# A change to a kernel

A Trainium2 kernel in raw Bass. Each change is traced through the code before it is run; then its result is given, and at the end why.

## The inputs

From the reference program:

~~~python
kernel_name = 'mk_xattn_seq_d1_seqx_r4_8c71c4'
~~~

The reference program's inputs, by name, type and shape:

~~~text
x: float32 [4, 512, 256]
ctx_1024: float32 [4, 1024, 256]
L0_xattn_sa_wq: float32 [256, 256]
L0_xattn_sa_bq: float32 [256]
L0_xattn_sa_wk: float32 [256, 256]
L0_xattn_sa_bk: float32 [256]
L0_xattn_sa_wv: float32 [256, 256]
L0_xattn_sa_bv: float32 [256]
L0_xattn_sa_wo: float32 [256, 256]
L0_xattn_sa_bo: float32 [256]
L0_xattn_ca_wq: float32 [256, 256]
L0_xattn_ca_bq: float32 [256]
L0_xattn_ca_wk: float32 [256, 256]
L0_xattn_ca_bk: float32 [256]
L0_xattn_ca_wv: float32 [256, 256]
L0_xattn_ca_bv: float32 [256]
L0_xattn_ca_wo: float32 [256, 256]
L0_xattn_ca_bo: float32 [256]
L0_xattn_ln1_g: float32 [256]
L0_xattn_ln1_b: float32 [256]
L0_xattn_ln2_g: float32 [256]
L0_xattn_ln2_b: float32 [256]
L0_xattn_ln3_g: float32 [256]
L0_xattn_ln3_b: float32 [256]
L0_xattn_router_w: float32 [256, 8]
L0_xattn_router_b: float32 [8]
L0_xattn_e_w1: float32 [8, 256, 1024]
L0_xattn_e_b1: float32 [8, 1024]
L0_xattn_e_w2: float32 [8, 1024, 256]
L0_xattn_e_b2: float32 [8, 256]
~~~

## The kernel

This version passes the check below. Parts that the changes do not touch are left out, as marked.

~~~python
import concourse.bass as bass
from concourse import mybir
from contextlib import ExitStack
F32 = mybir.dt.float32
BF16 = mybir.dt.bfloat16
I32 = mybir.dt.int32
U32 = mybir.dt.uint32
ACT = mybir.ActivationFunctionType
ALU = mybir.AluOpType
X = mybir.AxisListType.X
P = 128
B, S, SE, D = 4, 512, 1024, 256
H, HD = 16, 16
E, FF = 8, 1024
DC, FC = D // P, FF // P
QT, ET = S // P, SE // P
TT = B * QT
TOK = B * S
G = 4
UNITS = H // G
# ... lines 21 to 32 left out
CAP = TOK + P
ROW = D + 2
LAST_BATCH = TT - QT
# ... lines 36 to 40 left out
class Count:
    def __init__(self, per, ring=1):
        self.n, self.per, self.pad = 0, per, -per % ring
        self.taken = 0
        self.register, self.end = None, None
    def at(self, k=0):
        return self.n + k if self.register is None else self.register * (self.per + self.pad) + (self.n + k)
    def turns(self, of, amount, k=0):
        n = amount * (self.n // of + k)
        return n if self.register is None else self.register * (self.per // of * amount) + n
    def next(self):
        self.n += 1
        self.taken += 1
        if self.n == self.end:
            self.n += self.pad
            return 1 + self.pad
        return 1
    def enter(self, register):
        self.register, self.end = register, self.n + self.per
    def leave(self, runs):
        assert self.n == self.end + self.pad, (self.n, self.end, self.pad)
        self.n += (runs - 1) * (self.per + self.pad)
        self.register, self.end = None, None
def counted(ev):
# ... lines 65 to 75 stand in the diff
            ("stack", s) for s in range(SPLITS))
        per = {name: 0 for name in names}
        for ev in BODY:
            for name in counted(ev):
                per[name] += 1
        self.named = {name: Count(per[name], RING if name in ("v", "a") else 1) for name in names}
        self.v, self.a, self.step = self.named["v"], self.named["a"], self.named["step"]
        self.split, self.rows = self.named["split"], self.named["rows"]
        self.tile, self.pv = self.named["tile"], self.named["pv"]
        self.begun, self.unit = self.named["begun"], self.named["unit"]
        self.out, self.norm = self.named["out"], self.named["norm"]
        self.load_x, self.load_ctx, self.load_res = self.named["load_x"], self.named["load_ctx"], self.named["load_res"]
        self.stack = [self.named[("stack", s)] for s in range(SPLITS)]
        assert self.rows.per % AHEAD_ROWS == 0 and all(c.per % 2 == 0 for c in (self.split, self.tile, self.unit, self.pv))
    def do(self, step, ev, where):
        names = counted(ev)
        want = {name: self.named[name].taken + names.count(name) for name in names}
        step(ev, where)
        for name, n in want.items():
            while self.named[name].taken < n:
                self.named[name].next()
            assert self.named[name].taken == n, (ev, name)
# ... lines 98 to 102 left out
def walk(eng, c, step):
    for ev in START:
        c.do(step, ev, Where(None))
    with eng.Fori(0, LOOPED) as r:
        for x in c.named.values():
            x.enter(r)
        for ev in BODY:
            c.do(step, ev, Where(r))
    for x in c.named.values():
        x.leave(LOOPED)
    for ev in REST:
        c.do(step, ev, Where(None))
def max_steps(kind, u):
# ... lines 116 to 120 left out
    return tiles + [("max_parts", kind, u)]
def with_rows(items, after=2):
    out, due = [], []
    for it in items:
# ... lines 125 to 128 left out
        if it[0] == "max_parts":
            due.append((after, ("max_rows",) + it[1:]))
    return out + [e for _, e in due]
def score_steps(kind, u, kt):
    wide = 1 if kind or kt < 2 else 2 if kt == 2 else 4
    groups = [tuple(range(j, j + wide)) for j in range(0, G, wide)]
    return [("score", kind, u, kt, js, js == groups[-1]) for js in groups]
LEAD = 14
AHEAD = 6.0
def max_weight(ev):
    if ev[0] == "max_parts":
        return 2.0
    if ev[0] == "max_rows":
        return 0.5
    return 1.0 if ev[1] else 0.15 + len(ev[3]) * (ev[4] + 1) * P / 512
def attention_steps(units, pieces, maxima, held=3):
    seq = []
    weigh = None
    for n, (kind, u) in enumerate(units):
        turn = None
        for kt in range(ET if kind else QT):
            steps = score_steps(kind, u, kt)
            weight = (1.0 if kind else 1.0 - 0.2 * kt) * (4.0 / len(steps))
            for i, e in enumerate(steps):
                seq += [(x, 0) for x in pieces.get((n, kt, i), [])]
                seq.append((e, weight))
                if i == min(1, len(steps) - 1):
                    if turn and kt == 1:
                        seq.append((turn, 0))
                    if weigh:
                        seq += [(x, 0) for x in weigh]
                        if weigh[-1][0] == "o_out":
                            turn = ("o_turn",) + weigh[-1][1:]
            weigh = [("weigh", kind, u, kt)]
        weigh.append(("o_out", kind, u))
    own = maxima[:maxima.index(("max_rows", 1, 0))] if ("max_rows", 1, 0) in maxima else maxima
    t, starts = 0.0, []
    for e, x in seq:
        if e[0] == "score" and e[3] == 0 and e[4][0] == 0 and t > 0:
            starts.append((t, ("max_rows",) + e[1:3]))
        t += x
    cost = [max_weight(e) for e in maxima]
    upto = [sum(cost[:i + 1]) for i in range(len(cost))]
    due = [(max(s - AHEAD, 0.0), upto[maxima.index(e)]) for s, e in starts if e in own]
    due.append((t, upto[len(maxima) - held - 1]))
    out, now, cur, taken = [], 0.0, 0.0, 0
    for e, x in seq:
        if now > 0 and e[0] == "score" and e[3] == 0 and e[4][0] == 0 and ("max_rows",) + e[1:3] in own[taken:]:
            stop = taken + maxima[taken:].index(("max_rows",) + e[1:3]) + 1
            out += maxima[taken:stop]
            taken, cur = stop, max(cur, upto[stop - 1])
        out.append(e)
        rate = max((n - cur) / max(s - now, x, 1e-6) for s, n in due if n > cur or s == t)
        cur += max(rate, 0.0) * x
        now += x
        while taken < len(maxima) - held and upto[taken] <= cur + 1e-6:
            out.append(maxima[taken])
            taken += 1
    out += weigh + pieces.get("end", []) + maxima[taken:]
    return out + [("o_turn",) + weigh[-1][1:]]
SELF = [(0, u) for u in range(UNITS)]
CROSS = [(1, u) for u in range(UNITS)]
def fixed(b):
    return lambda r: b
SELF_IN = [("split", 0), ("split", 2), ("split", 1), ("split", 3), ("values", 0, 0), ("values", 0, 1)]
POS = {"q1": (0, 0, 0), "v3": (0, 1, 0), "att1": (0, 1, 0), "out1": (0, 2, 0), "stats1": (0, 2, 0), "k2": (0, 3, 0), "norm1": (0, 4, 0),
       "k3": (0, 5, 0), "turn1": (0, 6, 0), "route": (0, 7, 0), "bias": (2, 0, 0),
# ... lines 196 to 199 left out
def make_steps():
    first_max = with_rows([e for u in range(UNITS) for e in max_steps(0, u)])
    per_batch = [e for k, u in SELF + CROSS[1:] + CROSS[:1] for e in max_steps(k, u)]
    all_max = with_rows(max_steps(1, 0) + per_batch * (B - 1) + [e for u in range(1, UNITS) for e in max_steps(1, u)])
    per = len(per_batch) + len(SELF + CROSS)
    cut = len(max_steps(1, 0)) + 1 + LEAD
    start = [("load_x", fixed(0)), ("load_ctx", fixed(0)), ("load_res", fixed(0))] + SELF_IN + [("constants",), ("load_x", fixed(1))]
    early = len(max_steps(0, 0)) + 5
    start += first_max[:early] + [("rest_in",), ("add_bias",)]
    pieces = {(0, 1, 0): [("split", 4)], (0, 2, 0): [("split", 5)], (1, 0, 0): [("values", 1, 0)], (1, 2, 0): [("values", 1, 1)],
              (2, 0, 0): [("values", 1, 2)]}
# ... lines 211 to 219 stand in the diff
        def at(name):
            n, *rest = POS[name]
            return (n + (u1 if name in AFTER_SELF else 0), *rest)
# ... lines 223 to 236 stand in the diff
            put(*at("att0"), ("att_turn", 0))
            put(*at("out0"), ("out", 0))
            put(*at("stats0"), ("stats", 0), *loads["res"])
            put(*at("norm0"), ("norm", 0, s_tile, False))
            put(*at("turn0"), ("norm_turn", 0))
            put(*at("q0"), ("turned",), ("split", 8))
            put(*at("k0"), ("split", 4))
            put(*at("k1"), ("split", 5))
            if self_next:
                for name, e in (("s0", ("split", 0)), ("s2", ("split", 2)), ("s1", ("split", 1)), ("s3", ("split", 3)),
                                ("sv0", ("values", 0, 0)), ("sv1", ("values", 0, 1))):
                    put(*at(name), e)
            put(*at("v0"), ("values", 1, 0))
            put(*at("v1"), ("values", 1, 1))
            put(*at("v2"), ("values", 1, 2))
        else:
            put(0, 1, 2, ("split", 6))
            put(0, 2, 0, ("split", 7))
# ... lines 255 to 271 stand in the diff
def decoder_layer(nc, a, out):
    ctx = ExitStack()
    with ctx:
        def sb(name, shape, dt=F32):
            return ctx.enter_context(nc.sbuf_tensor(name, shape, dt))
        def sem(name):
            return ctx.enter_context(nc.semaphore(name))
        parts_dram = nc.dram_tensor("parts_scratch", (SPLITS, PARTS, P, S), BF16).ap()
        max_dram = nc.dram_tensor("max_scratch", (2, PARTS, G * S), BF16).ap()
        slots_dram = nc.dram_tensor("slots_in", (E * CAP, ROW), F32).ap()
        y_dram = nc.dram_tensor("token_out", (3 * TOK + P, D), F32).ap()
        x2_all = sb("x2_all", [P, TT, ROW])
        top_val = sb("top_val", [P, TT, 8])
# ... lines 285 to 288 left out
        token_i = sb("token_i", [P, TT], I32)
        big = [sb(f"stack_or_weights{i}", [P, 2, DC * FF]) for i in range(2)]
        w1 = [t[:, 0, :].rearrange("p (c n) -> p c n", c=DC) for t in big]
# ... lines 292 to 294 left out
        logits = sb("logits", [P, TT, E])
        ident = sb("ident", [P, P])
        ident_b = sb("ident_b", [P, P], BF16)
        ln_gb = sb("ln_gb", [P, 6, D])
        stats = sb("stats", [P, QT, 6])
# ... lines 300 to 303 left out
        v_bank = [ctx.enter_context(nc.psum_tensor(f"v_bank{i}", [P, 512], F32)) for i in range(RING)]
        a_bank = [ctx.enter_context(nc.psum_tensor(f"a_bank{i}", [P, 512], F32)) for i in range(RING)]
        o_bank = [ctx.enter_context(nc.psum_tensor(f"o_bank{i}", [P, 512], F32)) for i in range(2)]
# ... lines 307 to 311 left out
        route = sem("route")
# ... lines 313 to 326 left out
        o_out = sem("o_out")
# ... lines 328 to 337 left out
        def sba(name, shape, dt=F32):
            return att_ctx.enter_context(nc.sbuf_tensor(name, shape, dt))
        w = {n: sba("w_" + n, [P, DC, D]) for n in ("sa_wq", "sa_wk", "sa_wv", "sa_wo", "ca_wq", "ca_wk", "ca_wv", "ca_wo")}
        router_w = sba("w_router", [P, DC, E])
        bias = {n: sba("b_" + n, [P, DC]) for n in ("sa_bq", "sa_bk", "sa_bv", "ca_bq", "ca_bk", "ca_bv")}
# ... lines 343 to 345 left out
        xt = sba("xt", [P, DC, S])
        ctxt = sba("ctxt", [P, DC, SE])
        xres = sba("xres", [P, QT, D])
        parts = [sba(f"parts{i}", [P, PARTS, S], BF16) for i in range(2)]
        rest = [sba(f"rest{i}", [P, S]) for i in range(2)]
# ... lines 351 to 357 left out
        o_t = sba("o_t", [P, DC, S])
# ... lines 359 to 391 left out
        class Routing:
# ... lines 393 to 406 left out
            def choose(self, step):
# ... lines 408 to 411 left out
                step(vec.tensor_tensor(self.one_hot, self.idx_f.unsqueeze(3).to_broadcast([P, 2, n, E]),
                                       expert_no[:, :].unsqueeze(1).unsqueeze(1).to_broadcast([P, 2, n, E]), ALU.is_equal))
                step(vec.tensor_tensor(self.taken, self.one_hot[:, 0].rearrange("p t e -> p (t e)"),
                                       self.one_hot[:, 1].rearrange("p t e -> p (t e)"), ALU.add))
# ... lines 416 to 419 left out
            def place(self, step, bank):
# ... lines 421 to 423 left out
                step(vec.tensor_tensor_scan(out=self.running.rearrange("p e t -> p (e t)"), data0=self.segment.rearrange("p e t -> p (e t)"),
                                            data1=self.total.rearrange("p e t -> p (e t)"), initial=0.0, op0=ALU.mult, op1=ALU.add))
                step(vec.tensor_tensor(self.slot, self.running, self.total, ALU.subtract))
                step(vec.tensor_tensor(self.slot, self.slot, within, ALU.add))
                step(vec.tensor_tensor(self.slot, self.slot, expert_end[:, :].unsqueeze(2).to_broadcast([P, E, n]), ALU.add))
                step(vec.tensor_tensor(self.picked, self.one_hot, self.slot.rearrange("p e t -> p t e").unsqueeze(1).to_broadcast([P, 2, n, E]),
                                       ALU.mult),
                     vec.tensor_tensor(expert_end[:, :], expert_end[:, :], self.running[:, :, n - 1], ALU.add))
                step(vec.reduce_sum(self.slot_f, self.picked, X))
                vec.tensor_copy(x2_all[:, self.t0:self.t0 + n, D + 1], self.idx_f[:, 0, :]).then_inc(slots_ready, 1)
# ... lines 434 to 437 left out
        def _(sp):
# ... lines 439 to 446 left out
            for i, n in enumerate(("sa_bo", "ca_bo")):
                sp.dma_start(out_b[:, i, :], a[n].rearrange("(o n) -> o n", o=1).to_broadcast([P, D])).then_inc(const_in, 16)
            for i, n in enumerate(("ln1_g", "ln1_b", "ln2_g", "ln2_b", "ln3_g", "ln3_b")):
                sp.dma_start(ln_gb[:, i, :], a[n].rearrange("(o n) -> o n", o=1).to_broadcast([P, D])).then_inc(const_in, 16)
            sp.dma_start(router_b[:, :], a["router_b"].rearrange("(o n) -> o n", o=1).to_broadcast([P, E])).then_inc(const_in, 16)
# ... lines 452 to 455 left out
            def step(ev, where):
                k, args = ev[0], ev[1:]
                if k == "split":
# ... lines 459 to 465 left out
                    if c.pv.n:
                        sp.wait_ge(pv_done, c.pv.at(2))
# ... lines 468 to 471 left out
                elif k == "experts_in":
                    sp.wait_ge(pv_done, c.pv.at(2))
                    for i in range(2):
                        load_weights(sp, i, i)
                elif k == "max_rows":
                    kind, u = args
                    c.v.next()
                    i, n = c.rows.n % 2, c.rows.n % AHEAD_ROWS
                    c.rows.next()
                    sp.wait_ge(v_free, c.v.at(RING))
                    sp.dma_start(max_dram[i].rearrange("j (c t) -> (j c) t", t=P), max_t[:, :]).then_inc(maxt_out, 16)
                    sp.wait_ge(maxt_out, c.rows.at() * 16 + 16)
# ... lines 484 to 486 left out
        def _(pool):
            c = Counts()
            def step(ev, where):
                k, args = ev[0], ev[1:]
                if k == "stats":
                    c.out.next()
                if k == "load_x":
# ... lines 494 to 497 left out
                elif k == "load_ctx":
# ... lines 499 to 502 left out
                elif k == "constants":
# ... lines 504 to 511 left out
                    nc.gpsimd.iota(token_i[:, :], [[P, TT]], base=0, channel_multiplier=1).then_inc(const_made, 1)
# ... lines 513 to 526 left out
                    nc.gpsimd.memset(x2_all[:, TT - QT:TT, 0:D], 0.0).then_inc(const_made, 1)
                elif k == "place":
                    pool.wait_ge(slots_ready, 2)
                    pool.wait_ge(kept, c.norm.at())
                    for t in range(LAST_BATCH):
                        for kk in range(2):
                            pool.indirect_dma_start(out=slots_dram, out_offset=bass.IndirectOffsetOnAxis(ap=early.slot_i[:, kk, t:t + 1], axis=0),
                                                    in_=x2_all[:, t, :], in_offset=None).then_inc(scattered, 16)
                    pool.wait_ge(scattered, 16 * 2 * LAST_BATCH)
                elif k == "split":
# ... lines 537 to 539 left out
                    nc.gpsimd.tensor_tensor(parts[i][:, 2, :], rest[i][:, :], parts[i][:, 1, :], ALU.subtract).then_inc(split_done, 1)
                elif k == "rest_in":
                    pool.wait_ge(const_in, 16 * N_LOADS)
                elif k == "add_bias":
                    pool.wait_ge(x_in, c.load_res.at() * 16)
                    nc.gpsimd.tensor_tensor(xres[:, :, :], xres[:, :, :], out_b[:, 0:1, :].to_broadcast([P, QT, D]), ALU.add).then_inc(bias_added, 1)
                elif k == "norm" and not args[2]:
                    kind, tile = args[0], args[1](where.r)
                    yk = y[kind]
                    c.norm.next()
                    gam, bet = (ln_gb[:, 2 * kind + i:2 * kind + i + 1, :].to_broadcast([P, QT, D]) for i in range(2))
                    pool.wait_ge(centred, c.norm.at() * QT)
                    nc.gpsimd.tensor_tensor(yk[:, :, :], yk[:, :, :], gam, ALU.mult).then_inc(scaled, 1)
                    pool.wait_ge(scaled, c.norm.at())
                    nc.gpsimd.tensor_tensor(yk[:, :, :], yk[:, :, :], bet, ALU.add).then_inc(y_ready, 1)
                    pool.wait_ge(y_ready, c.norm.at())
                    pool.sem_inc(passed, 1)
                    dst = x2_all[:, bass.ds(tile * QT, QT), 0:D]
                    if kind:
                        nc.gpsimd.tensor_copy(dst, yk[:, :, :]).then_inc(kept, 1)
                    else:
                        nc.gpsimd.tensor_tensor(dst, yk[:, :, :], out_b[:, 1:2, :].to_broadcast([P, QT, D]), ALU.add).then_inc(kept, 1)
                elif k == "load_res":
                    pool.dma_start(xres[:, :, :], x_d[:, bass.ds(args[0](where.r) * QT, QT), :]).then_inc(x_in, 16)
                elif k == "stats":
                    pool.wait_ge(mean_ready, c.out.at())
                    pool.sem_inc(passed, 1)
                    nc.gpsimd.tensor_scalar(rstd[:, :], mv[:, :, 1], EPS, None, ALU.add).then_inc(pool_step, 1)
# ... lines 568 to 571 left out
        def _(pe):
# ... lines 573 to 584 left out
            def transpose_y(kind):
                for ch in range(DC):
# ... lines 587 to 593 left out
            def step(ev, where):
                k, args = ev[0], ev[1:]
                if k == "split":
                    s = args[0]
                    wname, src, _, ch, t0 = projection(s)
                    if s == 0:
                        pe.wait_ge(xt_in, c.load_x.at() * 16)
                    elif s == 4:
                        pe.wait_ge(ctx_in, c.load_ctx.at() * 16)
# ... lines 603 to 632 left out
                elif k == "max_rows":
                    bank, n = v_next()
                    c.rows.next()
                    pe.wait_ge(maxp_ready, c.rows.at())
# ... lines 637 to 639 left out
                elif k == "score":
                    kind, u, kt, js, last_of_tile = args
                    if kt == 0 and js[0] == 0:
                        pe.wait_ge(max_in[c.begun.n % AHEAD_ROWS], c.begun.turns(AHEAD_ROWS, 16, 1))
                    bank, inc = a_next()
                    q0 = 0 if kind else kt * P
                    n = S - q0
                    for i, j in enumerate(js):
                        lhs = k_stack[kind][0:KM, G * u + j, kt * P:(kt + 1) * P]
# ... lines 649 to 653 left out
                    if last_of_tile:
                        probs_ready.append(c.a.at(RING))
                elif k == "weigh":
                    kind, u, kt = args
                    o = o_bank[c.unit.n % 2]
                    q0 = 0 if kind else kt * P
                    if kt == 0:
                        pe.wait_ge(o_out, c.unit.at(1))
                    pe.wait_ge(a_free, probs_ready.pop(0))
                    for j in range(G):
                        last = nc.tensor.matmul(o[32 * j:32 * (j + 1), q0:S], v_ext[kind][:, kt, G * u + j, :], probs[c.pv.n % 2][:, j, q0:S],
                                                start=(kt == 0), stop=(kt == (ET if kind else QT) - 1))
                    last.then_inc(pv_done, 1)
                    c.pv.next()
                elif k == "o_turn":
                    bank, n = v_next()
                    pe.wait_ge(o_out, c.unit.at(2))
                    for q in range(QT):
                        last = nc.tensor.transpose(bank[:, q * P:(q + 1) * P], o_sb[(c.unit.n - 1) % 2][:, q * P:(q + 1) * P], ident[:, :])
                    last.then_inc(v_full, n)
                elif k == "att_turn":
                    pe.wait_ge(v_free, c.v.at(RING))
                    transpose_y(args[0])
                elif k == "out":
                    kind = args[0]
                    pe.wait_ge(a_free, c.a.at(RING))
                    for pair in range(QT // 2):
                        bank, n = v_next()
                        for i in range(2):
                            t = 2 * pair + i
                            for kk in range(DC):
                                last = nc.tensor.matmul(bank[:, i * D:(i + 1) * D], o_t[:, kk, t * P:(t + 1) * P],
                                                        w["ca_wo" if kind else "sa_wo"][:, kk, :], start=(kk == 0), stop=(kk == DC - 1))
                        last.then_inc(v_full, n)
                elif k == "norm_turn":
                    pe.wait_ge(y_ready, c.norm.at())
# ... lines 690 to 692 left out
                elif k == "turned":
                    pe.wait_ge(a_free, follow_up.pop())
                elif k == "constants":
                    pe.wait_ge(const_made, 13)
                    pe.wait_ge(const_cast, 1)
                elif k == "rest_in":
                    pe.wait_ge(const_in, 16 * N_LOADS)
                    pe.wait_ge(const_cast, CASTS)
                elif k == "cross_made":
                    pe.wait_ge(const_made, 17)
                elif k == "place":
                    bank, n = v_next()
                    pe.wait_ge(route, chosen(1))
                    early.rank(bank).then_inc(v_full, n)
                elif k == "route":
                    bank, n = v_next()
                    for q in range(QT):
                        for kk in range(DC):
                            last = nc.tensor.matmul(bank[:, q * E:(q + 1) * E], o_t[:, kk, q * P:(q + 1) * P], router_w[:, kk, :],
                                                    start=(kk == 0), stop=(kk == DC - 1))
# ... lines 713 to 716 left out
        def _(sc):
            sc.wait_ge(first_in, 16 * FIRST_LOADS)
            sc.sem_inc(a_free, RING)
            sc.sem_inc(o_out, 2)
# ... lines 721 to 726 left out
            def to_o_t(bname=None):
                for ch in range(DC):
# ... lines 729 to 731 left out
            def step(ev, where):
                k, args = ev[0], ev[1:]
# ... lines 734 to 742 left out
                elif k == "values":
# ... lines 744 to 747 left out
                elif k == "score":
                    kind, u, kt, js, last_of_tile = args
                    q0 = 0 if kind else kt * P
# ... lines 751 to 756 left out
                    if last_of_tile:
                        c.tile.next()
                elif k == "o_out":
                    sc.wait_ge(pv_done, c.pv.at(2))
                    nc.scalar.activation(o_sb[c.unit.n % 2][:, :], o_bank[c.unit.n % 2][:, :], ACT.Identity).then_inc(o_out, 1)
                    c.unit.next()
                elif k == "att_turn":
                    to_o_t("ca_bv" if args[0] else "sa_bv")
                elif k == "norm_turn":
# ... lines 766 to 768 left out
        def _(dve):
# ... lines 770 to 783 left out
            def route_step(*instructions):
                for ins in instructions:
                    ins.then_inc(route, 1)
                    routed[0] += 1
                dve.wait_ge(route, routed[0])
            def step(ev, where):
                k, args = ev[0], ev[1:]
                if k == "split":
# ... lines 792 to 794 left out
                    p, r = parts[c.split.n % 2], rest[c.split.n % 2]
                    c.split.next()
                    dve.wait_ge(high_done, c.split.at())
                    nc.vector.scalar_tensor_tensor(out=r[:, :], in0=bank[:, :], scalar=bias[bname][:, ch:ch + 1], in1=p[:, 0, :],
                                                   op0=ALU.add, op1=ALU.subtract).then_inc(v_free, n)
# ... lines 800 to 807 left out
                elif k == "max_parts":
# ... lines 809 to 812 left out
                    else:
                        own(nc.vector.tensor_scalar(max_q[:, :], raw[:, :, 0], -1.0, None, ALU.mult))
# ... lines 815 to 818 left out
                elif k == "max_rows":
                    bank, n = v_job()
                    c.rows.next()
                    dve.wait_ge(maxt_out, c.rows.at() * 16)
                    nc.vector.tensor_copy(max_t[:, :], bank[0:PARTS * G * QT, 0:P // 2].bitcast(BF16)).then_inc(v_free, n)
                elif k == "o_turn":
                    kind, u = args
                    if u == 0 and c.norm.n:
                        dve.wait_ge(kept, c.norm.at())
                    dve.wait_ge(v_free, c.v.at(RING))
                    bank, n = v_job()
                    heads = bank[:, :].rearrange("p (q h e) -> p q h e", q=QT, e=2 * HD)
                    own(nc.vector.reciprocal(recip[:, :, :], heads[:, :, :, HD]))
                    nc.vector.tensor_tensor(y[kind][:, :, G * HD * u:G * HD * (u + 1)].rearrange("p q (h d) -> p q h d", d=HD),
                                            heads[:, :, :, 0:HD], recip[:, :, :].unsqueeze(3).to_broadcast([P, QT, G, HD]),
                                            ALU.mult).then_inc(v_free, n)
                elif k == "out":
                    kind = args[0]
                    dve.wait_ge(*((kept, c.norm.at()) if kind else (bias_added, c.load_res.at())))
                    for pair in range(QT // 2):
                        bank, n = v_job()
                        old = x2_all[:, bass.ds(args[1](where.r) * QT + 2 * pair, 2), 0:D] if kind else xres[:, 2 * pair:2 * pair + 2, :]
                        nc.vector.tensor_tensor(y[kind][:, 2 * pair:2 * pair + 2, :], bank[:, :].rearrange("p (t d) -> p t d", d=D),
                                                old, ALU.add).then_inc(v_free, n)
                elif k == "stats":
                    kind = args[0]
                    dve.wait_ge(v_free, c.v.at(RING))
                    own(*[nc.vector.bn_stats(stats[:, q, :], y[kind][:, q, :]) for q in range(QT)])
                    dve.sem_inc(passed, 1)
                    c.out.next()
                    for q in range(QT):
                        ins = nc.vector.bn_aggr(mv[:, q, :], stats[:, q, :])
# ... lines 851 to 857 left out
                elif k == "norm":
                    kind = args[0]
                    c.norm.next()
                    dve.wait_ge(rstd_ready, c.norm.at())
                    for q in range(QT):
                        nc.vector.tensor_scalar(y[kind][:, q, :], y[kind][:, q, :], mv[:, q, 0:1], rstd[:, q:q + 1], ALU.subtract,
                                                ALU.mult).then_inc(centred, 1)
                    if args[2]:
                        yk, dst = y[kind], x2_all[:, args[1](None) * QT:(args[1](None) + 1) * QT, 0:D]
                        gam, bet = (ln_gb[:, 2 * kind + i:2 * kind + i + 1, :].to_broadcast([P, QT, D]) for i in range(2))
                        dve.wait_ge(centred, c.norm.at() * QT)
                        nc.vector.tensor_tensor(yk[:, :, :], yk[:, :, :], gam, ALU.mult).then_inc(scaled, 1)
                        dve.wait_ge(scaled, c.norm.at())
                        nc.vector.tensor_tensor(yk[:, :, :], yk[:, :, :], bet, ALU.add).then_inc(y_ready, 1)
                        dve.wait_ge(y_ready, c.norm.at())
                        if kind:
                            nc.vector.tensor_copy(dst, yk[:, :, :]).then_inc(kept, 1)
                        else:
                            nc.vector.tensor_tensor(dst, yk[:, :, :], out_b[:, 1:2, :].to_broadcast([P, QT, D]), ALU.add).then_inc(kept, 1)
                elif k == "constants":
# ... lines 878 to 882 left out
                elif k == "rest_in":
                    dve.wait_ge(const_in, 16 * N_LOADS)
                    nc.vector.tensor_copy(expert_no[:, :], expert_i[:, :]).then_inc(const_cast, 1)
                    nc.vector.tensor_copy(x2_all[:, :, D], token_i[:, :]).then_inc(const_cast, 1)
                    dve.wait_ge(const_cast, 6)
                    nc.vector.tensor_scalar(expert_row[:, :], expert_no[:, :], float(CAP), None, ALU.mult).then_inc(const_cast, 1)
                    nc.vector.tensor_scalar(expert_end[:, :], expert_no[:, :], float(CAP), None, ALU.mult).then_inc(const_cast, 1)
                    dve.wait_ge(const_cast, CASTS)
                elif k == "cross_made":
                    dve.wait_ge(const_made, 17)
                elif k == "choose":
                    dve.wait_ge(v_free, c.v.at(RING))
                    early.choose(route_step)
                    assert routed[0] == chosen(1)
                elif k == "place":
                    bank, n = v_job()
                    last = early.place(route_step, bank)
# ... lines 900 to 902 left out
                elif k == "route":
                    bank, n = v_job()
                    nc.vector.tensor_tensor(logits[:, bass.ds(args[0](where.r) * QT, QT), :], bank[:, 0:QT * E].rearrange("p (q e) -> p q e", e=E),
                                            router_b[:, :].unsqueeze(1).to_broadcast([P, QT, E]), ALU.add).then_inc(v_free, n)
# ... lines 907 to 913 left out
        x_col = sb("x_col", [P, DC, P])
# ... lines 915 to 920 left out
        late = Routing(sb("route_late", [P, QT * D]), TT - QT, TT)
# ... lines 922 to 928 left out
        shifted = sb("shifted", [P, TT, E])
        exps = sb("exps", [P, TT, E])
        second = sb("second", [P, TT])
        exp_sum = sb("exp_sum", [P, TT])
        prob_step = sb("prob_step", [P, TT])
        gelu_warm = sb("gelu_warm", [P, 1])
        top_w = sb("top_w", [P, 2, TT])
        y_got = sb("y_got", [P, TT, 2, D])
# ... lines 937 to 944 left out
        step_ready, w_ready = sem("step_ready"), sem("w_ready")
        counts_ready = sem("counts_ready")
        scattered_late = sem("scattered_late")
        x_in_slots = sem("x_in_slots")
        row_ready = sem("row_ready")
        t_full, xcol_ready = sem("t_full"), sem("xcol_ready")
        h_full, gelu_done = sem("h_full"), sem("gelu_done")
        y_full, y_evac, y_stored = sem("y_full"), sem("y_evac"), sem("y_stored")
        to_half, to_ready = sem("to_half"), sem("to_ready")
        got = [sem(f"got{n}") for n in range(TT // QT)]
# ... lines 955 to 961 stand in the diff
        t_bank, y_bank = v_bank[1], v_bank[2]
        LAST = E // 2 - 1
        def expert_tiles(eng, e, body, row=None):
            first = eng.value_load(first_i[0:1, bass.ds(e, 1)], min_val=0, max_val=SLOT_TILES)
            count = eng.value_load(tiles_i[0:1, bass.ds(e, 1)], min_val=1, max_val=TOK // P)
            with eng.Fori(0, count) as i:
                g = nc.s_assert_within(eng.snap(first + i), 0, SLOT_TILES - 1,
                                       skip_runtime_bounds_check_because="all experts' tiles together are at most SLOT_TILES")
                if row is None:
                    body(g)
                else:
                    body(g, e * CAP + i * P)
            return first + count
        block = ctx.enter_context(nc.Block())
        @block.sync
        def _(sp):
            sp.dma_start(b1[:, :], a["e_b1"]).then_inc(moe_const, 16)
            sp.dma_start(b2[:, :, :], a["e_b2"].rearrange("(o e) n -> o e n", o=1).to_broadcast([P, E, D])).then_inc(moe_const, 16)
            sp.wait_ge(pads_ready, 1)
            sp.wait_ge(counts_ready, 1)
            for e in range(E):
                end = sp.value_load(end_i[0:1, e:e + 1], min_val=e * CAP, max_val=e * CAP + TOK)
                sp.dma_start(slots_dram[bass.ds(end, P), :], pad_rows[:, :]).then_inc(pads_out, 16)
# ... lines 985 to 1000 left out
            for k in range(2):
                g = nc.s_assert_within(sp.snap(first + count + k), 0, SLOT_TILES + 1,
                                       skip_runtime_bounds_check_because="all experts' tiles together are at most SLOT_TILES")
                load_tile(g, 0)
            sp.wait_ge(y_stored, (first + count) * 16)
            sp.sem_inc(passed, 1)
            y_view = y_dram.rearrange("(t p) d -> p t d", p=P)
            for n in range(TT // QT):
                for k in range(2):
# ... lines 1010 to 1016 stand in the diff
        def _(pool):
            nc.gpsimd.memset(pad_rows[:, :], 0.0).then_inc(moe_made, 1)
            nc.gpsimd.iota(pad_i[:, :], [[0, 1]], base=2 * TOK, channel_multiplier=1).then_inc(moe_made, 1)
            pool.wait_ge(moe_made, 2)
            nc.gpsimd.tensor_copy(pad_rows[:, D:D + 1], pad_i[:, :]).then_inc(pads_ready, 1)
            pool.wait_ge(slots_ready, 4)
            for t in range(TT - QT, TT):
                for k in range(2):
                    pool.indirect_dma_start(out=slots_dram, out_offset=bass.IndirectOffsetOnAxis(ap=late.slot_i[:, k, t - late.t0:t - late.t0 + 1], axis=0),
                                            in_=x2_all[:, t, :], in_offset=None).then_inc(scattered_late, 16)
            pool.wait_ge(scattered_late, 16 * 2 * QT)
            pool.wait_ge(counts_ready, 1)
            pool.sem_inc(counts_ready, 1)
            def tile(g):
                pool.wait_ge(to_ready, g + 1)
                pool.wait_ge(y_evac, g + 2)
                pool.sem_inc(passed, 1)
                pool.indirect_dma_start(out=y_dram, out_offset=bass.IndirectOffsetOnAxis(ap=to_i[:, 0:1], axis=0),
# ... lines 1035 to 1040 stand in the diff
            late.rank(v_bank[0]).then_inc(rank_full, 1)
            def transpose_row(g):
                pe.wait_ge(row_ready, g + 1)
                for c in range(DC):
                    last = nc.tensor.transpose(t_bank[:, c * P:(c + 1) * P], x_row[:, c * P:(c + 1) * P], ident[:, :])
                last.then_inc(t_full, 1)
            pe.wait_ge(counts_ready, 2)
            transpose_row(0)
            def tile(i, g):
                pe.wait_ge(xcol_ready, g + 1)
                for f in range(FC):
                    pe.wait_ge(gelu_done, g * FC + f + 1)
                    for c in range(DC):
                        last = nc.tensor.matmul(h_bank[f % HB][:, 0:P], w1[i][:, c, f * P:(f + 1) * P], x_col[:, c, :],
                                                start=(c == 0), stop=(c == DC - 1))
# ... lines 1056 to 1067 left out
        def _(sc):
# ... lines 1069 to 1086 left out
            for n in range(TT // QT):
# ... lines 1088 to 1090 left out
                for q in range(QT):
                    t = n * QT + q
                    nc.scalar.activation(x2_all[:, t, 0:D], x2_all[:, t, 0:D], ACT.Identity, bias=shift_m[:, q:q + 1],
                                         scale=rstd[:, q:q + 1]).then_inc(normed, 1)
        @block.vector
        def _(dve):
            dve.sem_inc(y_evac, 1)
            nc.vector.memset(ones_f[:, :], 1.0).then_inc(route, 1)
            done = [chosen(1) + placed(1) + 1]
            def step(*instructions):
                for ins in instructions:
                    ins.then_inc(route, 1)
                    done[0] += 1
                dve.wait_ge(route, done[0])
            late.choose(step)
            assert done[0] == chosen(2)
            dve.wait_ge(rank_full, 1)
            late.place(step, v_bank[0]).then_inc(slots_ready, 1)
            step(nc.vector.tensor_tensor(tiles_f[:, :], expert_end[:, :], expert_row[:, :], ALU.subtract),
                 nc.vector.tensor_copy(end_i[:, :], expert_end[:, :]))
            step(nc.vector.tensor_scalar(tiles_f[:, :], tiles_f[:, :], float(P - 1), None, ALU.add))
# ... lines 1112 to 1115 left out
            step(nc.vector.tensor_tensor_scan(out=tiles_run[:, :], data0=ones_f[:, :], data1=tiles_f[:, :], initial=0.0,
                                              op0=ALU.mult, op1=ALU.add))
            step(nc.vector.tensor_tensor(first_f[:, :], tiles_run[:, :], tiles_f[:, :], ALU.subtract))
            nc.vector.tensor_copy(first_i[:, :], first_f[:, :]).then_inc(counts_ready, 1)
            step(nc.vector.tensor_tensor(shifted[:, :, :], logits[:, :, :], top_val[:, :, 0:1].to_broadcast([P, TT, E]), ALU.subtract))
# ... lines 1121 to 1124 left out
            step(nc.vector.tensor_tensor(prob_step[:, :], second[:, :], exp_sum[:, :], ALU.mult))
            nc.vector.tensor_tensor(prob_step[:, :], prob_step[:, :], exp_sum[:, :], ALU.subtract).then_inc(step_ready, 1)
            dve.wait_ge(w_ready, 1)
            step(nc.vector.tensor_scalar(top_w[:, 1, :], prob_step[:, :], 1.0, None, ALU.add))
            step(nc.vector.reciprocal(top_w[:, 0, :], top_w[:, 1, :]))
            step(nc.vector.tensor_tensor(top_w[:, 1, :], top_w[:, 0, :], prob_step[:, :], ALU.mult))
            dve.wait_ge(counts_ready, 2)
            def copy_column(g):
                dve.wait_ge(t_full, g + 1)
                nc.vector.tensor_copy(x_col[:, :, :], t_bank[:, 0:D].rearrange("p (c t) -> p c t", c=DC)).then_inc(xcol_ready, 1)
# ... lines 1135 to 1142 left out
            with dve.Fori(0, E // 2) as pair:
                for i in range(2):
                    e = 2 * pair + i
                    def tile(g):
# ... lines 1147 to 1151 left out
                        nc.vector.tensor_scalar(to_f[:, :], if_second, expert_no[:, bass.ds(e, 1)], float(TOK), ALU.not_equal, ALU.mult).then_inc(to_half, 1)
                        dve.wait_ge(to_half, g + 1)
                        dve.sem_inc(passed, 1)
                        nc.vector.tensor_tensor(to_i[:, :], to_f[:, :], token, ALU.add).then_inc(to_ready, 1)
                        dve.wait_ge(y_full, g + 1)
                        nc.vector.tensor_tensor(y_row[:, :], y_bank[:, 0:D], b2[:, bass.ds(e, 1), :].rearrange("p o d -> p (o d)"),
                                                ALU.add).then_inc(y_evac, 1)
# ... lines 1159 to 1165 left out
            def combine(n):
                ts = range(n * QT, (n + 1) * QT)
                dve.wait_ge(got[n], 32)
                for k in range(2):
                    fstep(*[nc.vector.scalar_tensor_tensor(out=x2_all[:, t, 0:D], in0=y_got[:, t, k, :], scalar=top_w[:, k, t:t + 1],
                                                           in1=x2_all[:, t, 0:D], op0=ALU.mult, op1=ALU.add) for t in ts])
                fstep(*[nc.vector.bn_stats(stats[:, t % QT, :], x2_all[:, t, 0:D]) for t in ts])
                if n:
                    dve.wait_ge(normed, n * QT)
                fstep(*[nc.vector.bn_aggr(mv[:, t % QT, :], stats[:, t % QT, :]) for t in ts])
                nc.vector.tensor_scalar(rstd[:, :], mv[:, :, 1], EPS, None, ALU.add).then_inc(var_ready, 1)
            def invert(n):
                dve.wait_ge(root_ready, n + 1)
                fstep(nc.vector.reciprocal(rstd[:, :], rstd[:, :]))
                nc.vector.scalar_tensor_tensor(out=shift_m[:, :], in0=mv[:, :, 0], scalar=-1.0, in1=rstd[:, :], op0=ALU.mult,
                                               op1=ALU.mult).then_inc(move_ready, 1)
                dve.wait_ge(move_ready, n + 1)
            def stretch(n):
# ... lines 1184 to 1194 stand in the diff
    "ln1_g", "ln1_b", "ln2_g", "ln2_b", "ln3_g", "ln3_b", "router_w", "router_b", "e_w1", "e_b1", "e_w2", "e_b2"]
def kernel(**inputs):
    import numpy as _np
    import concourse.bacc as _bacc
    from concourse import mybir as _mybir
    from concourse.bass_utils import run_bass_kernel_spmd as _run
    given = {k.replace("L0_xattn_", ""): _np.asarray(v) for k, v in inputs.items()}
    x = given["x"].reshape(TOK, D)
    given["x"], given["xT"] = x, x.T
    given["ctxT"] = given.pop("ctx_1024").reshape(B * SE, D).T
# ... lines 1205 to 1215 left out
~~~

## The check

Each version is built for the chip and then run in the instruction-level simulator with its race detector on. The run must end, and the outputs must be finite and agree with the reference within bounds. A version can fail by a data race, a semaphore race, a deadlock, NaN or inf, wrong values, a read of memory that it has not written, or a refusal by the build. The simulator fills memory that was never written with NaN and refuses most reads of bytes that still belong to an earlier tile.

## Change 1, to the kernel above

~~~diff
--- before.py
+++ after.py
@@ -65,11 +65,15 @@
     k = ev[0]
     if k == "split":
         return ["v", "split", ("stack", ev[1])]
-    return {"values": ["a"], "max": ["v"], "max_parts": ["step"] * 4, "max_rows": ["v", "rows"],
-            "score": ["a"] + (["tile"] if k == "score" and ev[5] else []) + (["begun"] if k == "score" and ev[3] == 0 and ev[4][0] == 0 else []), "weigh": ["pv"], "o_out": ["unit"], "o_turn": ["v", "step"],
-            "att_turn": ["a"] * DC, "norm_turn": ["a"] * DC, "out": ["v"] * (QT // 2), "stats": ["out"] + ["step"] * (2 * QT - 1),
-            "norm": ["norm"], "route": ["v"], "add_bias": [], "load_x": ["load_x"],
-            "load_ctx": ["load_ctx"], "load_res": ["load_res"], "turned": [], "experts_in": [], "constants": [], "rest_in": [], "cross_made": [], "choose": [], "place": ["v"]}[k]
+    if k == "score":
+        kt, heads, last_of_tile = ev[3:]
+        return ["a"] + (["tile"] if last_of_tile else []) + (["begun"] if kt == 0 and heads[0] == 0 else [])
+    if k in ("turned", "add_bias", "experts_in", "constants", "rest_in", "cross_made", "choose"):
+        return []
+    return {"values": ["a"], "max": ["v"], "max_parts": ["step"] * 4, "max_rows": ["v", "rows"], "weigh": ["pv"],
+            "o_out": ["unit"], "o_turn": ["v", "step"], "att_turn": ["a"] * DC, "norm_turn": ["a"] * DC,
+            "out": ["v"] * (QT // 2), "stats": ["out"] + ["step"] * (2 * QT - 1), "norm": ["norm"], "route": ["v"], "place": ["v"],
+            "load_x": ["load_x"], "load_ctx": ["load_ctx"], "load_res": ["load_res"]}[k]
 class Counts:
     def __init__(self):
         names = ("v", "a", "split", "rows", "tile", "pv", "begun", "unit", "out", "norm", "step", "load_x", "load_ctx", "load_res") + tuple(
@@ -211,9 +215,9 @@
     start += attention_steps(SELF, pieces, first_max[early:], held=0)
     start += [("cross_made",), ("att_turn", 0), ("split", 0), ("out", 0), ("stats", 0), ("load_res", fixed(1)), ("split", 2), ("norm", 0, fixed(0), True), ("norm_turn", 0), ("turned",),
               ("split", 8), ("split", 1), ("split", 3), ("values", 0, 0), ("values", 0, 1)] + all_max[:cut]
-    def run(kinds, maxima, before, after_self, nxt, self_next, c_tile, s_tile, loads):
-        units = CROSS[:1] + (SELF if kinds else []) + CROSS[1:]
-        u1 = 1 + (UNITS if kinds else 0)
+    def run(with_self, maxima, self_next, c_tile, s_tile, loads):
+        units = CROSS[:1] + (SELF if with_self else []) + CROSS[1:]
+        u1 = 1 + (UNITS if with_self else 0)
         p = {}
         def put(n, kt, i, *e):
             p.setdefault((n, kt, i), []).extend(e)
@@ -223,14 +227,13 @@
         put(*at("q1"), ("split", 9))
         put(*at("v3"), ("values", 1, 3))
         put(*at("att1"), *loads["x"])
-        if before:
-            put(*at("att1"), ("att_turn", 1))
-            put(*at("out1"), ("out", 1, c_tile))
-            put(*at("stats1"), ("stats", 1))
-            put(*at("norm1"), ("norm", 1, c_tile, False))
-            put(*at("turn1"), ("norm_turn", 1))
-            put(*at("route"), ("turned",), ("route", c_tile))
-        if kinds:
+        put(*at("att1"), ("att_turn", 1))
+        put(*at("out1"), ("out", 1, c_tile))
+        put(*at("stats1"), ("stats", 1))
+        put(*at("norm1"), ("norm", 1, c_tile, False))
+        put(*at("turn1"), ("norm_turn", 1))
+        put(*at("route"), ("turned",), ("route", c_tile))
+        if with_self:
             put(*at("k2"), ("split", 6))
             put(*at("k3"), ("split", 7), *loads["ctx"])
             put(*at("bias"), ("add_bias",))
@@ -255,17 +258,17 @@
             put(0, 2, 2, ("experts_in",))
             put(1, 1, 0, ("choose",))
             put(1, 3, 0, ("place",))
-        return attention_steps(units, p, maxima, held=3 if kinds else 0)
-    body = run(True, all_max[cut:cut + per], True, True, True, True,
+        return attention_steps(units, p, maxima, held=3 if with_self else 0)
+    body = run(True, all_max[cut:cut + per], True,
                lambda r: (B - 1) - r * (B - 1),
                lambda r: r + 1,
                {"x": [("load_x", lambda r: r + 2)], "ctx": [("load_ctx", lambda r: r + 1)], "res": [("load_res", lambda r: r + 2)]})
     assert all_max[cut:cut + per] == all_max[cut + per:cut + 2 * per]
     at = cut + 2 * per
     end = at + per
-    rest = run(True, all_max[at:end], True, True, True, False, fixed(1), fixed(3),
+    rest = run(True, all_max[at:end], False, fixed(1), fixed(3),
                {"x": [], "ctx": [("load_ctx", fixed(3))], "res": []})
-    rest += run(False, all_max[end:], True, False, False, False, fixed(2), None, {"x": [], "ctx": [], "res": []})
+    rest += run(False, all_max[end:], False, fixed(2), None, {"x": [], "ctx": [], "res": []})
     rest += [("att_turn", 1), ("out", 1, fixed(3)), ("stats", 1), ("norm", 1, fixed(3), True), ("norm_turn", 1), ("turned",), ("route", fixed(3))]
     return start, body, rest
 START, BODY, REST = make_steps()
@@ -955,7 +958,8 @@
         fin_step = sem("fin_step")
         var_ready, root_ready = sem("var_ready"), sem("root_ready")
         move_ready, normed = sem("move_ready"), sem("normed")
-        fin_ready = sem("fin_ready")
+        stretched = sem("stretched")
+        fin_ready, last_ready = sem("fin_ready"), sem("last_ready")
         out_done = sem("out_done")
         HB = 4
         h_bank = [a_bank[0], a_bank[1], a_bank[2], v_bank[0]]
@@ -1010,7 +1014,10 @@
                     sp.dma_start(y_got[:, n * QT:(n + 1) * QT, k, :], y_view[:, k * TT + n * QT:k * TT + (n + 1) * QT, :]).then_inc(got[n], 16)
             out_view = out.rearrange("(t p) d -> p t d", p=P)
             for n in range(TT // QT):
-                sp.wait_ge(fin_ready, n + 1)
+                if n < TT // QT - 1:
+                    sp.wait_ge(fin_ready, n + 1)
+                else:
+                    sp.wait_ge(last_ready, 1)
                 sp.dma_start(out_view[:, n * QT:(n + 1) * QT, :], x2_all[:, n * QT:(n + 1) * QT, 0:D]).then_inc(out_done, 16)
             sp.wait_ge(out_done, 16 * TT // QT)
         @block.gpsimd
@@ -1035,6 +1042,12 @@
                                         in_=y_row[:, :], in_offset=None).then_inc(y_stored, 16)
             with pool.Fori(0, E) as e:
                 expert_tiles(pool, e, tile)
+            for n in range(TT // QT - 1):
+                x2 = x2_all[:, n * QT:(n + 1) * QT, 0:D]
+                pool.wait_ge(normed, (n + 1) * QT)
+                nc.gpsimd.tensor_tensor(x2, x2, ln_gb[:, 4:5, :].to_broadcast([P, QT, D]), ALU.mult).then_inc(stretched, 1)
+                pool.wait_ge(stretched, n + 1)
+                nc.gpsimd.tensor_tensor(x2, x2, ln_gb[:, 5:6, :].to_broadcast([P, QT, D]), ALU.add).then_inc(fin_ready, 1)
         @block.tensor
         def _(pe):
             pe.wait_ge(route, chosen(2))
@@ -1184,11 +1197,9 @@
                 x2 = x2_all[:, n * QT:(n + 1) * QT, 0:D]
                 dve.wait_ge(normed, (n + 1) * QT)
                 fstep(nc.vector.tensor_tensor(x2, x2, ln_gb[:, 4:5, :].to_broadcast([P, QT, D]), ALU.mult))
-                nc.vector.tensor_tensor(x2, x2, ln_gb[:, 5:6, :].to_broadcast([P, QT, D]), ALU.add).then_inc(fin_ready, 1)
+                nc.vector.tensor_tensor(x2, x2, ln_gb[:, 5:6, :].to_broadcast([P, QT, D]), ALU.add).then_inc(last_ready, 1)
             for n in range(TT // QT):
                 combine(n)
-                if n:
-                    stretch(n - 1)
                 invert(n)
             stretch(TT // QT - 1)
 _INS = ["x", "xT", "ctxT"] + [f"{k}_{n}" for k in ("sa", "ca") for n in ("wq", "bq", "wk", "bk", "wv", "bv", "wo", "bo")] + [
~~~

### Trace

1. The hunks, in order.
   - `counted`: the dictionary is split, with `score` and the empty events moved to early returns. It touches the `Count` counters only.
   - `run`: parameters `before`, `after_self` and `nxt` go, and `kinds` becomes `with_self`. The `if before:` guard is removed, and the three calls and `held=` are adjusted.
   - Semaphores `stretched` and `last_ready` are added.
   - SP output loop: n = 0..2 waits on `fin_ready`, n = 3 on `last_ready`.
   - Pool: after the expert loop, it does the gamma multiply and beta add on `x2_all` for n = 0..2.
   - DVE: `stretch` signals `last_ready`. The call `stretch(n - 1)` in the loop goes, while `stretch(3)` stays.

2. `counted`. A score event is `("score", kind, u, kt, js, js == groups[-1])`, so `ev[3:]` is exactly three items: kt, js, last. The old text tested `ev[5]` for `tile`, and `ev[3] == 0 and ev[4][0] == 0` for `begun`; the new tests are the same. A score with kt=0, js=(0,), last False gives `["a","begun"]` both ways. A kind-0, kt=3 score has wide=4, js=(0,1,2,3), last True, giving `["a","tile"]` both ways.
   The seven empty events were all `[]` before. The remaining keys are values, max, max_parts, max_rows, weigh, o_out, o_turn, att_turn, norm_turn, out, stats, norm, route, place, load_x, load_ctx and load_res. Each keeps its list, and none of the old keys is missing. No counter moves.

3. `run`. Is any removed parameter still read? Between the diff's context and the printed lines the whole body is on the page. It uses `self_next`, `c_tile`, `s_tile`, `loads`, `maxima` and `with_self`, and neither `after_self` nor `nxt` occurs in it.
   `before` was True in all three old calls, so the unguarded puts are the same events in the same order. Calls: body was (True, …, True, True, True, True), now `self_next` True. The first rest call had `self_next` False and still does. The second had kinds False and self_next False, now `run(False, all_max[end:], False, fixed(2), None, …)`. Positional count is with_self, maxima, self_next, c_tile, s_tile, loads = six, and each call passes six. START, BODY and REST are unchanged.

4. New pool block, first trip. TT = 16 and QT = 4, so TT // QT = 4 and the pool handles n = 0, 1, 2.
   n=0: `pool.wait_ge(normed, 4)`. ScalarE writes `x2_all[:, t, 0:D]` with `.then_inc(normed, 1)` for t = 0..3. Can 4 be reached before those four finish? The only printed incrementer is ScalarE. Its queue is strict FIFO according to the Trainium skill's TensorE page, and increments attached to engine instructions fire on completion. The fourth increment belongs to t = 3. Closed.
   Middle trip n=1 waits for 8, and the last pool trip n=2 waits for 12. DVE's n=3 waits for 16. ScalarE makes 16 increments in all.

5. Pool read-after-write of its own output. The Trainium skill's GPSIMD page warns that consecutive Pool instructions do not order the cores against each other. Here the multiply does `.then_inc(stretched, 1)`, then `pool.wait_ge(stretched, n + 1)`, then the add. Values are 1, 2, 3, with one incrementer, each awaited before the next. The multiply of trip n+1 touches another tile range. Closed by that wait.

6. Operand legality. `x2` is `x2_all[:, n*4:(n+1)*4, 0:D]`, fp32 in SBUF with row step ROW = 258 elements. Its starts are multiples of 4 bytes. The second operand is `ln_gb[:, 4:5, :].to_broadcast([P, QT, D])`, fp32 SBUF, shape [128, 4, 256]. No PSUM is involved. In-place elementwise work on identical ranges reads and writes the same element. Rows 4 and 5 of `ln_gb` are ln3_g and ln3_b by the SP loading order, the same indices as DVE's `stretch`.
   Is `ln_gb` visible to Pool? Its loads raise `const_in`, and Pool's `rest_in` waits `16 * N_LOADS`. The definition of N_LOADS is left out. Pool already reads `ln_gb` in `norm` behind that same wait, and the expert block comes later still. The bytes persist because `ln_gb` comes from `sb`, not the attention-only `sba`.

7. Who else touches tile n while Pool works? DVE's `combine(n + 1)` writes tiles of n+1, `y_got` is read only, and ScalarE's next activations write n+1. DVE's `combine(n)` writes of tile n precede `var_ready`, and the ACT activation follows. The ACT waits (lines 1088-1090) are left out but untouched, and they ordered ACT against DVE before as well.
   Column D of `x2_all` is outside 0:D. Pool's late scatter reads tiles 12..15, which Pool does not write, and `scattered_late` is awaited in full. The early scatter of 0..11 is awaited by `pool.wait_ge(scattered, 16 * 2 * LAST_BATCH)`. Closed.

8. Does removing `stretch(n - 1)` drop a wait that DVE needed? The lost waits are `normed >= n*QT` and its fstep wait. ScalarE's activation n−1 reads `shift_m` and `rstd`, and DVE overwrites `rstd` in `combine(n)` and `shift_m` in `invert(n)`. `combine(n)` holds `if n: dve.wait_ge(normed, n * QT)` before `bn_aggr` and the `rstd` write. For n=1 that is 4, for n=3 it is 12, the same value the removed call waited for. So both overwrites stay ordered.
   `mv` read in `invert` was written by `bn_aggr` inside `fstep`. `rstd` passes through `root_ready`, n+1. `stats` for the next trip is overwritten after the fstep of `bn_aggr`. Closed.

9. fstep counting. Its definition lies in lines 1159-1165, left out. The removed calls are made through the same helper, three fewer times at one fin_step increment each. Whether another engine waits on `fin_step` is not in any printed line; such a wait is not assumed.

10. SP side. n=0,1,2 wait `fin_ready` 1, 2, 3, which Pool alone raises, one per completed add. Could add n=1 complete before add n=0? Between them Pool waits `stretched >= 2`, raised by the multiply after add 0. Each Q7 core starts its share of an instruction after its share of the previous one, and completion needs all eight cores, so add 0 completes no later than multiply 1. The wait before add 1 therefore covers add 0.
    n=3 waits `last_ready >= 1`, raised only by DVE's final add, since `stretch` is now called once. The DMA of tiles 12..15 therefore follows DVE's add. If both engines had raised one semaphore, different increments could have met one wait; the split avoids this. `out_done` reaches 64 = 16 * 16 // 4.

11. Deadlock. Pool now waits on `normed`, whose chain is ACT ← DVE `combine` ← `got[n]` ← SP ← `y_stored`. SP waits `y_stored >= (first + count) * 16`. Those DMAs are all issued inside Pool's expert loop, before the new wait, and each completes by itself once issued. DVE waits on ACT but never on Pool in this tail. SP waits `fin_ready` only after issuing all `y_got` loads. There is no cycle.

12. DVE and Pool may block each other on the shared SBUF pair: DVE's `scalar_tensor_tensor` has two SBUF inputs. The Trainium skill's SBUF page calls that an exclusive lock held for one instruction, so it costs time and not values. All operands start at partition 0, so the differing-quadrant hang does not apply.

13. Arithmetic. Pool's elementwise path is fp32, and the order, multiply then add, is kept. SBUF does not grow, and two more semaphores are a small addition.

14. Weighing. The two schedule hunks reproduce the same event lists. The riskiest new access is Pool's in-place update of `x2_all` beside ScalarE and DVE. It is closed by `pool.wait_ge(normed, (n + 1) * QT)` on entry, `stretched` in between and `fin_ready` on exit, with DVE's lost wait still present in `combine`. No fault was found; the residue is the left-out fstep and ACT lines. The forecast is a pass.

Verdict before the run: it passes the check (chance of passing: 91 in 100).

### Result

The version passed the check.

## Why change 1 passed

A near version failed with a semaphore race:

~~~text
SemaphoreRace: DVE (I-11791) increments semaphore 183:fin_ready from 3 to 4 and is not ordered after SP (I-10786)'s wait for it >= 1, which can be met by Pool (I-10881) (incremented it to 1) and also by this update: on hardware the wait may pass after either.
~~~

From that version to this one:

~~~diff
--- before.py
+++ after.py
@@ -960,5 +960,5 @@
         move_ready, normed = sem("move_ready"), sem("normed")
         stretched = sem("stretched")
-        fin_ready = sem("fin_ready")
+        fin_ready, last_ready = sem("fin_ready"), sem("last_ready")
         out_done = sem("out_done")
         HB = 4
@@ -1015,5 +1015,8 @@
             out_view = out.rearrange("(t p) d -> p t d", p=P)
             for n in range(TT // QT):
-                sp.wait_ge(fin_ready, n + 1)
+                if n < TT // QT - 1:
+                    sp.wait_ge(fin_ready, n + 1)
+                else:
+                    sp.wait_ge(last_ready, 1)
                 sp.dma_start(out_view[:, n * QT:(n + 1) * QT, :], x2_all[:, n * QT:(n + 1) * QT, 0:D]).then_inc(out_done, 16)
             sp.wait_ge(out_done, 16 * TT // QT)
@@ -1195,5 +1198,5 @@
                 dve.wait_ge(normed, (n + 1) * QT)
                 fstep(nc.vector.tensor_tensor(x2, x2, ln_gb[:, 4:5, :].to_broadcast([P, QT, D]), ALU.mult))
-                nc.vector.tensor_tensor(x2, x2, ln_gb[:, 5:6, :].to_broadcast([P, QT, D]), ALU.add).then_inc(fin_ready, 1)
+                nc.vector.tensor_tensor(x2, x2, ln_gb[:, 5:6, :].to_broadcast([P, QT, D]), ALU.add).then_inc(last_ready, 1)
             for n in range(TT // QT):
                 combine(n)
~~~

The rule is in the message: a wait must not be one that an increment it did not count can also meet, unless that increment is ordered after the wait or after the increments that the wait counted. The easiest place to break it was the signal to SP that a block of four tiles is finished, because the final passes are now split between Pool (n = 0..2) and DVE (n = 3).

In the near version both engines raised `fin_ready`. DVE's last add waits for `normed` at 16, and no printed wait holds it behind Pool's adds. SP's first `fin_ready` wait, for 1, could be met by Pool's first add or by DVE's. The message names exactly these: Pool's increment to 1 and DVE's increment from 3 to 4. Had DVE's come first, SP could have stored tiles 0..3 before Pool finished them (not run).

The passing version sends DVE's add to `last_ready`, and SP takes `sp.wait_ge(last_ready, 1)` only for n = 3. Pool alone raises `fin_ready`, to 1, 2 and 3. Its adds cannot be counted out of turn, because `pool.wait_ge(stretched, n + 1)` stands before each one.

The data is covered by `pool.wait_ge(normed, (n + 1) * QT)` on entry. The wait lost with `stretch(n - 1)` is still made by `dve.wait_ge(normed, n * QT)` in `combine`.

The trace in hindsight. The forecast was right. Step 10 decided it: one raising engine for each semaphore, with "the split avoids this" naming the very race that the near version's message reports.

Recounted: `TT` is 16, giving four output blocks; `fin_ready` ends at 3, `last_ready` at 1, `normed` at 16 and `out_done` at 64; three `stretch` calls go from DVE.

Step 9 and the ordering against ScalarE in step 7 rested on left-out lines (the `fstep` definition and the ACT waits). Step 6 left `N_LOADS` unseen. The simulator's pass settles those doubts for the simulated program. It does not settle Q7 core timing on a chip; there the argument is the `stretched` wait.

To carry over. When part of a loop's work moves to another engine while a third engine counts completions on one semaphore, list every incrementer of that semaphore. If one engine's increment could meet a wait that does not count it, and is ordered neither after that wait nor after the increments the wait counts, give each engine its own semaphore and check which one each wait uses.
